# A change to a kernel

A Trainium2 kernel in Tile. Each change is traced through the code before it is run; then its result is given, and at the end why.

## The inputs

The reference program's inputs, by name, type and shape:

~~~text
L0_attn_x: float32 [4, 1024, 256]
L0_attn_wq: float32 [256, 256]
L0_attn_w_down: float32 [256, 128]
L0_attn_wk_up: float32 [128, 256]
L0_attn_wv_up: float32 [128, 256]
L0_attn_wo: float32 [256, 256]
L0_ffn_q_nw: float32 [255, 256]
L0_ffn_q_nb: float32 [255]
L0_ffn_q_w1: float32 [256, 256, 16]
L0_ffn_q_b1: float32 [256, 16]
L0_ffn_q_w2: float32 [256, 16, 256]
L0_ffn_q_b2: float32 [256, 256]
L0_ffn_k_nw: float32 [255, 256]
L0_ffn_k_nb: float32 [255]
L0_ffn_k_w1: float32 [256, 256, 16]
L0_ffn_k_b1: float32 [256, 16]
L0_ffn_k_w2: float32 [256, 16, 256]
L0_ffn_k_b2: float32 [256, 256]
L0_ffn_v_nw: float32 [255, 256]
L0_ffn_v_nb: float32 [255]
L0_ffn_v_w1: float32 [256, 256, 16]
L0_ffn_v_b1: float32 [256, 16]
L0_ffn_v_w2: float32 [256, 16, 256]
L0_ffn_v_b2: float32 [256, 256]
L0_ffn_f_nw: float32 [255, 256]
L0_ffn_f_nb: float32 [255]
L0_ffn_f_w1: float32 [256, 256, 16]
L0_ffn_f_b1: float32 [256, 16]
L0_ffn_f_w2: float32 [256, 16, 256]
L0_ffn_f_b2: float32 [256, 256]
~~~

## The kernel

This version passes the check below. Parts that the changes do not touch are left out, as marked.

~~~python
import math
from contextlib import ExitStack, contextmanager
from itertools import chain, islice
import numpy as np
import concourse.bacc as bacc
import concourse.bass as bass
import concourse.tile as tile
from concourse import mybir
from concourse._compat import with_exitstack
from concourse.bass_utils import run_bass_kernel_spmd
from concourse.bass_types import dram_disjoint_views
from concourse.masks import make_identity, make_upper_triangular
F32 = mybir.dt.float32
BF16 = mybir.dt.bfloat16
I32 = mybir.dt.int32
# ... lines 16 to 19 left out
DRAM = bass.MemoryType.DRAM
P = 128
B, T, E = 4, 1024, 256
NTOK = B * T
NT = NTOK // P
TPB = T // P
KC = E // P
DEPTH = 8
NODES = 2**DEPTH - 1
LEAVES = 2**DEPTH
LW = 16
EPB = P // LW
NBLK = LEAVES // EPB
BLK_LEVEL = 5
NGRP = (NTOK - NBLK) // P + NBLK
GCOL = 64
NSLOT = NGRP * P
FFFS = ("q", "k", "v", "f")
XW = E + 1
GT = 4
GTOK = GT * P
H = 16
HD = E // H
HPAD = 32
LAT = E // 2
PAGE = 64
NEG = -1.0e30
C_JC, C_G, C_B, C_N2, C_EID, C_PID = 0, 32, 96, 128, 256, 257
C_COLS = 258
def bc(ap, axis, n):
    v = ap.unsqueeze(axis)
    shape = list(v.shape)
    shape[axis] = n
    return v.to_broadcast(shape)
@with_exitstack
def macaron_kernel(ctx: ExitStack, tc: tile.TileContext, a: dict, out: bass.AP):
    nc = tc.nc
    const = ctx.enter_context(tc.tile_pool(name="const", bufs=1))
    resid = ctx.enter_context(tc.tile_pool(name="resid", bufs=1))
    dram = ctx.enter_context(tc.tile_pool(name="dram", bufs=1, space=DRAM))
    psum = {}
    @contextmanager
    def banks(pairs, singles, few=0):
        with ExitStack() as es:
            for key, bufs in (("two", pairs), ("big", singles), ("sm", few)):
                if bufs:
                    psum[key] = es.enter_context(
                        tc.tile_pool(name=f"p{key}", bufs=bufs, space=PSUM, reuse_waits="tile")
# ... lines 68 to 80 left out
    def sm(shape):
        return bank("sm", shape)
    xres = resid.tile([P, NT, E], F32, name="xres")
    moments = [resid.tile([P, NT, 2], F32, name=f"moments{i}") for i in range(2)]
    xn = None
# ... lines 86 to 91 left out
    cst = const.tile([P, C_COLS], F32, name="cst")
    nc.sync.dma_start(cst, a["cst"])
    pid = cst[:, C_PID : C_PID + 1]
# ... lines 95 to 103 left out
    with tc.tile_pool(name="nodes", bufs=2) as np_, banks(0, 8):
        nc.vector.memset(nwT[:, :, :, NODES:], 0.0)
        nc.vector.memset(thr, 0.0)
        for f, nm in enumerate(FFFS):
# ... lines 108 to 123 left out
        row = np_.tile([P, LEAVES], F32, name="row", bufs=1)
# ... lines 125 to 133 left out
        past = np_.tile([P, 2, DEPTH], F32, name="past", bufs=1)
# ... lines 135 to 165 left out
        for r in range(2):
# ... lines 167 to 175 left out
            nc.vector.tensor_scalar(
                by, row[:, : NBLK + 1], float(EPB), num[:, r : r + 1], ALU.mult, ALU.is_le
            )
            nc.vector.tensor_sub(leafs[:, r, :NBLK], by[:, :NBLK], by[:, 1:])
            nc.vector.tensor_copy(leafs[:, r, NBLK : NBLK + 1], num[:, r : r + 1])
            blk = np_.tile([P, 1], F32, name="blk")
# ... lines 182 to 193 stand in the diff
            rows.rearrange("(g p) c -> p g c", p=P), bc(zero[:, :width], 1, n // P)
        )
    def rows_moments(pool, dst, src):
        st = pool.tile([P, 6], F32, name="bn_st", tag="bn_st")
        nc.vector.bn_stats(st, src)
        nc.vector.bn_aggr(dst, st)
# ... lines 200 to 205 left out
        nc.scalar.activation(s, var, AF.Sqrt, scale=E / (E - 1.0))
# ... lines 207 to 212 left out
    def transposed(pool, src, nm, bufs=None):
        pt = sm([P, KC, P])
        for c in range(KC):
            nc.tensor.transpose(pt[:, c, :], src[:, c * P : (c + 1) * P], ident)
        dst = pool.tile([P, KC, P], F32, name=nm, tag=nm, bufs=bufs)
        nc.scalar.copy(dst, pt)
        return dst
    def x_of(t):
# ... lines 221 to 243 stand in the diff
                    nwT[:, c, f, r * P : (r + 1) * P],
                    xT[:, c, :],
                    start=(c == 0),
                    stop=(c == KC - 1),
# ... lines 248 to 256 stand in the diff
                    anc[:, r, lc * P : (lc + 1) * P],
                    bits[:, r, :],
                    start=(r == 0),
                    stop=(r == 1),
# ... lines 261 to 268 stand in the diff
                    hot[:, lc, i * P : (i + 1) * P],
                    leafs[:, lc, :],
# ... lines 271 to 282 stand in the diff
        before(0)
        for k in range(n + 3):
            for j in (k - 1, k - 3, k, k - 2):
                if 0 <= j < n:
                    if j == k:
                        live[k] = route(pool, f, k * GT, oh, acc, leaf)
# ... lines 289 to 291 left out
    def tiles_of(pool, n, most):
        m1 = pool.tile([P, NBLK, most], BF16, name="m1", tag="m1")
        nc.vector.tensor_tensor(
            m1, bc(n, 2, most), bc(cst[:, C_JC : C_JC + most], 1, NBLK), ALU.is_gt
        )
        ng = pool.tile([P, NBLK], F32, name="ng", tag="ng")
        nc.vector.tensor_reduce(ng, m1, AX.X, ALU.add)
        return ng
    def ends_of(pool, nm, ng, base):
        end = pool.tile([P, NBLK], F32, name=nm, tag=nm)
        onesf = cst[:, C_B + 1 : C_B + 2].to_broadcast([P, NBLK])
        nc.vector.tensor_tensor_scan(end, onesf, ng, base, ALU.mult, ALU.add)
        return end
    def counts(pool, acc, t):
        pc = sm([P, NBLK])
        nc.tensor.matmul(pc, ones, acc[:, t], start=True, stop=True)
# ... lines 308 to 327 stand in the diff
        for part, t0 in slot:
            if t0 == lo:
                nc.vector.tensor_copy(part, sf)
    def first_row(pool, end, ng):
        first = pool.tile([P, NBLK], F32, name="first", tag="first")
        nc.vector.tensor_sub(first, end, ng)
        nc.vector.tensor_scalar_mul(first, first, float(P))
        return first
    def ended(pool, gb, end, h):
        gs = slice(h * GCOL // 2, (h + 1) * GCOL // 2)
        m2 = pool.tile([P, GCOL // 2, NBLK], BF16, name="m2", tag="m1")
        nc.vector.tensor_tensor(
            m2, bc(cst[:, C_G : C_G + GCOL][:, gs], 2, NBLK), bc(end, 1, GCOL // 2), ALU.is_ge
        )
        nc.vector.tensor_reduce(gb[:, gs], m2, AX.X, ALU.add)
    def tile_blocks(gb, end, gblk, sel):
        nc.vector.tensor_scalar_min(gb, gb, float(NBLK - 1))
        nc.vector.tensor_copy(gblk[:, :NGRP], gb[:1, :NGRP])
        nc.vector.tensor_copy(gblk[:, NGRP:], end[:1, NBLK - 1 :])
        nc.vector.tensor_scalar(sel, gb[: 3 * NBLK, :], mod32[: 3 * NBLK], None, ALU.is_equal)
    def place(pool, oh, acc, slot, gblk, sel):
        ng = tiles_of(pool, counts(pool, acc, NT), NT)
        end = ends_of(pool, "gend", ng, 0.0)
        first = first_row(pool, end, ng)
        yield
        for h in range(2):
            ranks(pool, oh, acc, slot, h * NT // 2, (h + 1) * NT // 2, first)
            yield
        gb = pool.tile([P, GCOL], F32, name="gb", tag="gb")
        for h in range(2):
# ... lines 358 to 402 stand in the diff
                return part[:, t - t0 : t - t0 + 1]
    def scatter(f, slot, views, lo=0, hi=NT):
        for t in range(lo, hi):
            nc.gpsimd.indirect_dma_start(
                out=views[t],
                out_offset=bass.IndirectOffsetOnAxis(ap=slot_of(slot, t), axis=0),
                in_=row_of(f, t),
                in_offset=None,
            )
# ... lines 412 to 414 left out
        w2 = pool.tile([P, NBLK, E], F32, name=f"w2_{FFFS[f]}", tag="w2")
# ... lines 416 to 418 left out
    def load_part(pool, f, hf, c):
        raw = pool.tile([P, P, LW], F32, name=f"raw_{FFFS[f]}{hf}{c}", tag="raw", bufs=2)
        nc.sync.dma_start(raw, a[f"{FFFS[f]}_w1"][hf * P : (hf + 1) * P, c * P : (c + 1) * P])
        return raw
    def load_raw(pool, f):
        b1 = pool.tile([3 * NBLK, P], F32, name=f"b1_{FFFS[f]}", tag="b1")
        for k in range(3):
            nc.sync.dma_start(
                b1[k * NBLK : (k + 1) * NBLK, :],
# ... lines 428 to 440 stand in the diff
            dst = w1[:, c, hf * nb_half : (hf + 1) * nb_half, :].rearrange(
                "p b (e l) -> p l b e", l=LW
            )
            for l0 in range(0, LW, 4):
                pw = sm([P, 4, P])
# ... lines 446 to 452 stand in the diff
                if l0 + 4 == LW and k + 1 + len(raws) < len(PART):
                    raws.append(load_part(pool, f, *PART[k + 1 + len(raws)]))
                yield
    PRE = 4
    REGS = 16
    def spare_leaves(*what):
# ... lines 459 to 465 stand in the diff
        )
        with ExitStack() as es:
            for lo, hi in zip(SPARE, SPARE[1:]):
# ... lines 469 to 479 stand in the diff
            pa = sm([P, KC, P])
            for c in range(KC):
                nc.tensor.transpose(pa[:, c, :], xg[:, x0 + c * P : x0 + (c + 1) * P], ident)
            xT = pool.tile([P, KC, P], F32, name="xgT", tag="xgT", bufs=3)
            nc.vector.tensor_copy(xT, pa)
            return xT
        def hidden(g, xg, xT):
# ... lines 487 to 497 left out
            for c in range(KC):
                nc.tensor.matmul(
                    ph, xT[:, c, :], w1[:, c, bass.ds(blk[g], 1), :], start=(c == 0), stop=False
                )
            nc.tensor.matmul(
                ph, sel[:, g : g + 1].to_broadcast([3 * NBLK, P]), b1p, start=False, stop=True
            )
            hm = pool.tile([P, P], F32, name="hm", tag="hm", bufs=3)
# ... lines 506 to 511 stand in the diff
            nc.tensor.transpose(pt, hm, ident)
            hid = pool.tile([P, P], F32, name="hid", tag="hid", bufs=3)
            nc.scalar.activation(hid, pt, func)
            return hid
        def result(g, hid):
            po = sm([P, E])
# ... lines 518 to 524 stand in the diff
                rows[g + PRE] = load(g + PRE)
            if lo <= g - 4:
                result(g - 4, hids.pop(g - 4))
            if lo <= g - 1 < hi:
                hms[g - 1] = hidden(g - 1, rows.pop(g - 1), turned.pop(g - 1))
            if lo <= g < hi:
# ... lines 531 to 535 left out
    def fetch(pool, f, t, slot, bufs=3, tag=None):
        tag = f"y_{FFFS[f] if tag is None else tag}"
        y = pool.tile([P, E], F32, name=f"y_{FFFS[f]}", tag=tag, bufs=bufs)
        nc.gpsimd.indirect_dma_start(
            out=y,
            out_offset=None,
            in_=osrt[f],
            in_offset=bass.IndirectOffsetOnAxis(ap=slot_of(slot, t), axis=0),
        )
        return y
    def fetch_b2(pool, f, t, leaf, bufs=3, tag=None):
        tag = f"b2_{FFFS[f] if tag is None else tag}"
        b2 = pool.tile([P, E], F32, name=f"b2_{FFFS[f]}", tag=tag, bufs=bufs)
        nc.gpsimd.indirect_dma_start(
            out=b2,
            out_offset=None,
            in_=a[f"{FFFS[f]}_b2"],
# ... lines 553 to 559 stand in the diff
                nc.tensor.matmul(
                    ps[:, n0 : n0 + 512],
                    qT[:, c, i * P : (i + 1) * P],
                    kT[:, c, n0 : n0 + 512],
                    start=(c == 0),
                    stop=(c == KC - 1),
                )
# ... lines 567 to 573 stand in the diff
        return pr, rs
    def weigh(pool, vb, t, pr, rs):
        pT = pool.tile([P, TPB, P], F32, name="pT", tag="pT")
        hb = TPB // 2
        for h, copy in enumerate((nc.vector.tensor_copy, nc.scalar.copy)):
            pt = sm([P, hb, P])
            for j in range(hb):
                n0 = (h * hb + j) * P
                nc.tensor.transpose(pt[:, j, :], pr[:, n0 : n0 + P], ident)
            copy(pT[:, h * hb : (h + 1) * hb], pt)
        po = sm([P, E])
        for j in range(TPB):
            nc.tensor.matmul(po, pT[:, j, :], vb[:, j, :], start=(j == 0), stop=(j == TPB - 1))
        nc.vector.scalar_tensor_tensor(x_of(t), po, rs, x_of(t), ALU.mult, ALU.add)
    def ffn(first: bool, last: bool):
        nonlocal xn
        def drain(*gens):
            for g in gens:
                for _ in g:
                    pass
        def stage(es, name, bufs, side="left"):
            return es.enter_context(
                tc.tile_pool(name=name, bufs=bufs, side=side, reuse_waits="tile")
            )
        with ExitStack() as es:
            xn = stage(es, "xnp", 1).tile([P, NT, E + 2], F32, name="xn")
# ... lines 600 to 606 stand in the diff
                        for lo, hi in zip(lows, lows[1:])
                    ]
                )
                leaf.append(idx.tile([P, NT], I32, name=f"leaf_{nm}"))
                gblk.append(idx.tile([1, GCOL], I32, name=f"gblk_{nm}"))
                sel.append(idx.tile([3 * NBLK, GCOL], BF16, name=f"sel_{nm}"))
                b1p.append(idx.tile([3 * NBLK, P], BF16, name=f"b1p_{nm}"))
            def hots_of(pool, f, bufs):
                nm = FFFS[f]
                oh = pool.tile([P, NT, NBLK], BF16, name=f"oh_{nm}", tag="oh", bufs=bufs)
                acc = pool.tile([P, NT + 1, NBLK], BF16, name=f"acc_{nm}", tag="acc", bufs=bufs)
                nc.vector.memset(acc[:, 0], 0.0)
                return oh, acc
            def with_steps(main, *sides):
                side = chain(*sides)
                for _ in main:
                    next(side, None)
                drain(side)
            qs = ExitStack()
            with ExitStack() as ws, banks(0, 8):
                wp, lp = stage(ws, "w", 1), stage(ws, "leaves", 2)
# ... lines 628 to 634 stand in the diff
                    with ExitStack() as rt:
                        hp = stage(rt, "head", 2)
                        scale = None
                        if first:
                            mom = hp.tile([P, NT, 2], F32, name="mom", bufs=1)
# ... lines 640 to 642 left out
                        def norms(k):
# ... lines 644 to 657 left out
                            for i, t in enumerate(ts_):
                                nc.vector.tensor_scalar(
# ... lines 660 to 664 left out
                                    ALU.mult,
                                )
                        hot = hots_of(pp, 0, 2)
                        routes(hp, 0, *hot, leaf[0], norms)
# ... lines 669 to 693 stand in the diff
                            nonlocal w2
                            drain(islice(build, 3))
                            if k == 3:
                                w2 = load_second(nc.scalar, wp, 1)
                        routes(hp, 2, *hot, leaf[2], building)
                        drain(build)
                    raw2 = stage(hs, "raw2", 1)
                    what = tree(1, AF.Relu, w1, w2)
                    b1, ahead = load_raw(raw, 2)
                    ahead += [load_part(raw2, 2, *p) for p in PART[2:]]
# ... lines 704 to 712 stand in the diff
                qTs = [head.tile([P, KC, T], F32, name=f"qT{n}") for n in range(2)]
                kTs = [head.tile([P, KC, T], F32, name=f"kT{n}") for n in range(2)]
                def turned(pool, f, t, dst, bufs=3, tag=None):
                    y = fetch(pool, f, t, slot[f], bufs, tag)
                    b2 = fetch_b2(pool, f, t, leaf[f], bufs, tag)
                    yield
                    nc.vector.tensor_add(y, y, b2)
                    pt = sm([P, KC, P])
# ... lines 721 to 723 left out
                def coming():
                    live = []
                    for f, b, dst in ((1, 0, kTs), (0, 0, qTs), (1, 1, kTs)):
                        for i in range(TPB):
# ... lines 728 to 731 left out
                            if len(live) > 2:
                                drain(live.pop(0))
                            yield
                    drain(*live)
                what = tree(2, AF.Relu, w1, w2)
                with_steps(leaves(*what), coming())
                spare_leaves(*what)
# ... lines 739 to 749 stand in the diff
                    vb = ap.tile([P, TPB, E], F32, name="vb", tag="vb")
                    ready[b] = qTs[b % 2], kTs[b % 2], vb
                    late = []
                    for i in range(TPB):
                        t, n = b * TPB + i, slice(i * P, (i + 1) * P)
                        now = [value(vb, t, i)]
                        if b >= 2:
                            now.append(turned(ap, 1, t, kTs[b % 2][:, :, n]))
                        if b >= 1:
                            now.append(turned(ap, 0, t, qTs[b % 2][:, :, n]))
                        for g in now:
                            next(g)
                        drain(*late)
# ... lines 763 to 846 stand in the diff
        MROW, PROW = HD, HD + 1
        with ExitStack() as es:
            es.enter_context(banks(0, 6, 2))
            wp = es.enter_context(tc.tile_pool(name="aw", bufs=1, reuse_waits="tile"))
            ap = es.enter_context(tc.tile_pool(name="mla", bufs=2, reuse_waits="tile"))
            wq = wp.tile([P, KC, E], F32, name="wq_sb")
# ... lines 853 to 894 left out
            def heads_out(src):
                pt = sm([P, H // 4, P])
                for hg in range(H // 4):
                    nc.tensor.transpose(
                        pt[:, hg, :],
                        src[:, 4 * hg : 4 * hg + 4, :].rearrange("p h d -> p (h d)"),
                        ident,
                    )
# ... lines 903 to 911 stand in the diff
                if i == 0:
                    qTs[b] = ap.tile([P, H // 4, T], F32, name="qTh", tag="qTh")
                    kTs[b] = ap.tile([P, H // 4, T], F32, name="kTh", tag="kTh")
                z = ap.tile([P, E], F32, name="z", tag="z")
                nc.vector.tensor_scalar(
                    z, xres[:, t, :], mv[:, t, 0:1], rstd[:, t : t + 1], ALU.subtract, ALU.mult
# ... lines 918 to 981 left out
                pT = ap.tile([P, 2, QN], F32, name="pTh", tag="pTh", bufs=5)
# ... lines 983 to 996 left out
            def weigh(b, hg, qb, j, pTs, acc):
                off = max(0, (j - QB * qb) * P)
                for pair in range(2):
                    for u in range(2):
                        r = HPAD * (2 * pair + u)
                        nc.tensor.matmul(
                            acc[r : r + HPAD, off:],
                            vpads[b % 2][:, j, 4 * hg + 2 * pair + u, :],
                            pTs[pair][:, u, off:],
                            start=(j == 0),
                            stop=(j == QB * qb + QB - 1),
                        )
# ... lines 1009 to 1038 left out
            UNIT, LAG = 12, 10
# ... lines 1040 to 1061 left out
            urgent, ways_out = [], iter(())
            acc, behind = None, None
            prep, made = chain(*[prepare(0, i) for i in range(TPB)]), 0
            for n in range(len(units) * UNIT + LAG):
                first = n < UNIT
# ... lines 1067 to 1072 stand in the diff
                    if first:
                        made += sum(1 for _ in islice(prep, max(0, 5 * s[2] + 6 - made)))
                if n >= LAG:
                    m = n - LAG
                    w = (*units[m // UNIT], *ways[m % UNIT])
                pTs = [None, None]
                for wave in range(2):
                    if w:
                        pTs[1 - wave] = weights(*w, 1 - wave)
                    if s:
# ... lines 1083 to 1088 stand in the diff
                            if j == 0:
                                acc = sm([P, QN])
                            weigh(b, hg, qb, j, pTb, acc)
                            if j == QB * qb + QB - 1:
                                urgent.append(level(b, hg, qb, acc))
# ... lines 1094 to 1123 left out
    ffn(first=True, last=False)
    attention()
    ffn(first=False, last=True)
def _constants():
    p = np.arange(P, dtype=np.float32)[:, None]
    cst = np.zeros((P, C_COLS), np.float32)
# ... lines 1130 to 1158 left out
~~~

## The check

Each version is built for the chip and then run in the instruction-level simulator with its race detector on. The run must end, and the outputs must be finite and agree with the reference within bounds. A version can fail by a data race, a semaphore race, a deadlock, NaN or inf, wrong values, a read of memory that it has not written, or a refusal by the build. The simulator fills memory that was never written with NaN and refuses most reads of bytes that still belong to an earlier tile. Tile gives a tile its slot at its first write; tiles of one tag take their slots in the order in which the code first writes them, while other ready work may be reordered; a deadlock over slots is found when the kernel is built. The race detector takes semaphore waits and drains, with what follows from them, as order. Queue order serves between TensorE's matmuls and transposes, except in the row-tile case below; on another engine it does not order a compute instruction's write after an earlier compute instruction's read, whatever the distance. It also counts as data races, when nothing orders them, two engines on one PSUM bank and 32-partition quadrant, reads included; two matmuls from different row tiles of one tiling mode into one bank and quadrant; and two Pool instructions in which different Q7 cores both read or both write the same 16 partitions, the cores being counted from each operand's start partition. A wait on an engine's compute instruction covers its earlier compute instructions. Most reads of SBUF or PSUM bytes last written under another tensor's name are refused, padding included.

## Change 1, to the kernel above

~~~diff
--- before.py
+++ after.py
@@ -182,12 +182,14 @@
             nc.vector.tensor_reduce(blk, by, AX.X, ALU.add)
             nc.vector.tensor_scalar(blk, blk, -float(EPB), float(EPB), ALU.mult, ALU.add)
             nc.vector.tensor_add(leafs[:, r, NBLK + 1 :], blk, num[:, r : r + 1])
-    xs = [dram.tile([NSLOT, XW], F32, name=f"xs_{n}") for n in range(2)] * 2
+    xs = [dram.tile([NSLOT, XW], F32, name=f"xs_{n}") for n in range(2)]
     osrt = [dram.tile([NSLOT, E], F32, name=f"os_{nm}") for nm in FFFS[:3]]
-    osrt.append(osrt[0])
+    xs += [xs[0], dram.tile([NSLOT, XW + 1], F32, name="xs_f")]
+    ytok = dram.tile([NTOK, E], F32, name="ytok")
     SPARE = (48, 53, 58, NGRP)
-    zero = const.tile([P, XW], F32, name="zero")
-    nc.vector.memset(zero, 0.0)
+    zero = const.tile([P, XW + 1], F32, name="zero")
+    nc.vector.memset(zero[:, :XW], 0.0)
+    nc.vector.tensor_scalar_add(zero[:, XW:], pid, float(NTOK))
     def clear(queue, rows):
         n, width = rows.shape
         queue.dma_start(
@@ -221,23 +223,24 @@
         return xn[:, t, 1 : 1 + E]
     def row_of(f, t):
         lo = 1 - f % 2
-        return xn[:, t, lo : lo + XW]
+        return xn[:, t, lo : lo + XW + (f == 3)]
     def leaf_col(f):
         return 0 if f % 2 else E + 1
-    def route(pool, f, t, oh, acc, leaf):
-        xT = pool.tile([P, KC, GTOK], F32, name="xT", tag="xT")
-        for i in range(0, GT, 2):
+    def route(pool, f, t, oh, acc, leaf, n=GT):
+        xT = pool.tile([P, KC, GTOK], F32, name="xT", tag="xT")[:, :, : n * P]
+        for i in range(0, n, 2):
+            m = min(2, n - i)
             pt = sm([P, KC, 2 * P])
-            for k in range(2):
+            for k in range(m):
                 for c in range(KC):
                     nc.tensor.transpose(
                         pt[:, c, k * P : (k + 1) * P], x_of(t + i + k)[:, c * P : (c + 1) * P], ident
                     )
-            nc.scalar.copy(xT[:, :, i * P : (i + 2) * P], pt)
+            nc.scalar.copy(xT[:, :, i * P : (i + m) * P], pt[:, :, : m * P])
         yield
-        bits = pool.tile([P, 2, GTOK], BF16, name="bits", tag="bits")
+        bits = pool.tile([P, 2, GTOK], BF16, name="bits", tag="bits")[:, :, : n * P]
         for r in range(2):
-            pl = sm([P, GTOK])
+            pl = sm([P, n * P])
             for c in range(KC):
                 nc.tensor.matmul(
                     pl,
@@ -248,9 +251,9 @@
                 )
             nc.vector.tensor_scalar(bits[:, r, :], pl, thr[:, f, r : r + 1], None, ALU.is_gt)
         yield
-        hot = pool.tile([P, 2, GTOK], BF16, name="hot", tag="hot")
+        hot = pool.tile([P, 2, GTOK], BF16, name="hot", tag="hot")[:, :, : n * P]
         for lc in range(2):
-            ps = sm([P, GTOK])
+            ps = sm([P, n * P])
             for r in range(2):
                 nc.tensor.matmul(
                     ps,
@@ -261,8 +264,8 @@
                 )
             nc.scalar.activation(hot[:, lc, :], ps, AF.Relu, bias=oneb[:, lc : lc + 1])
         yield
-        pr = sm([P, GT, NBLK + 2])
-        for i in range(GT):
+        pr = sm([P, n, NBLK + 2])
+        for i in range(n):
             for lc in range(2):
                 nc.tensor.matmul(
                     pr[:, i, :],
@@ -271,12 +274,12 @@
                     start=(lc == 0),
                     stop=(lc == 1),
                 )
-        nc.vector.tensor_copy(oh[:, t : t + GT, :], pr[:, :, :NBLK])
-        for i in range(t, t + GT):
+        nc.vector.tensor_copy(oh[:, t : t + n, :], pr[:, :, :NBLK])
+        for i in range(t, t + n):
             nc.vector.tensor_tensor(acc[:, i + 1], acc[:, i], oh[:, i], ALU.add)
-        nc.vector.tensor_copy(leaf[:, t : t + GT], pr[:, :, NBLK])
+        nc.vector.tensor_copy(leaf[:, t : t + n], pr[:, :, NBLK])
         lc = leaf_col(f)
-        nc.vector.tensor_copy(xn[:, t : t + GT, lc : lc + 1], pr[:, :, NBLK + 1 :])
+        nc.vector.tensor_copy(xn[:, t : t + n, lc : lc + 1], pr[:, :, NBLK + 1 :])
     def routes(pool, f, oh, acc, leaf, before):
         n = NT // GT
         live = {}
@@ -308,20 +311,18 @@
         cnt = pool.tile([P, NBLK], F32, name="cnt", tag="cnt")
         nc.vector.tensor_copy(cnt, pc)
         return cnt
-    def ranks(pool, oh, acc, slot, lo, hi, first, second=None):
+    def ranks(pool, oh, acc, slot, lo, hi, first, skips=()):
         n, ts_ = hi - lo, slice(lo, hi)
         pr = sm([P, n, NBLK])
         nc.tensor.matmul(pr, tri, oh[:, ts_, :], start=True, stop=False)
         nc.tensor.matmul(pr, ones, acc[:, ts_, :], start=False, stop=True)
         row = pool.tile([P, n, NBLK], F32, name="row", tag="row")
-        if second:
+        nc.vector.tensor_tensor(row, pr, bc(first, 1, n), ALU.add)
+        for start, skip in skips:
             past = pool.tile([P, n, NBLK], F32, name="past", tag="past")
-            nc.vector.tensor_tensor(past, pr, bc(second[0], 1, n), ALU.is_ge)
-            nc.vector.tensor_tensor(past, past, bc(second[1], 1, n), ALU.mult)
-            nc.vector.tensor_tensor(row, pr, past, ALU.add)
-            nc.vector.tensor_tensor(row, row, bc(first, 1, n), ALU.add)
-        else:
-            nc.vector.tensor_tensor(row, pr, bc(first, 1, n), ALU.add)
+            nc.vector.tensor_tensor(past, pr, bc(start, 1, n), ALU.is_ge)
+            nc.vector.tensor_tensor(past, past, bc(skip, 1, n), ALU.mult)
+            nc.vector.tensor_tensor(row, row, past, ALU.add)
         nc.vector.tensor_tensor(row, row, oh[:, ts_, :], ALU.mult)
         sf = pool.tile([P, n], F32, name="sf", tag="sf", bufs=2)
         nc.vector.tensor_reduce(sf, row, AX.X, ALU.add)
@@ -358,45 +359,57 @@
             ended(pool, gb, end, h)
             yield
         tile_blocks(gb, end, gblk, sel)
-    EARLY = NT - TPB
-    def place_early(pool, oh, acc, slot):
-        ng = tiles_of(pool, counts(pool, acc, EARLY), EARLY)
-        end = ends_of(pool, "gend", ng, 0.0)
-        first = first_row(pool, end, ng)
-        full = pool.tile([P, NBLK], F32, name="full", tag="full")
-        nc.vector.tensor_scalar_mul(full, ng, float(P))
-        yield
-        for lo in range(0, EARLY, NT // 2):
-            ranks(pool, oh, acc, slot, lo, min(lo + NT // 2, EARLY), first)
+    RUNS = (0, NT - TPB, NT - GT, NT)
+    def in_runs(pool, oh, acc, slot, gblk, sel):
+        gb = pool.tile([P, GCOL], F32, name="gb", tag="gb")
+        ends, full, skips = [], None, []
+        def small(nm, k):
+            return pool.tile([P, NBLK], F32, name=f"{nm}{k}", tag=f"{nm}{k}")
+        def run(k):
+            nonlocal full
+            lo, hi = RUNS[k : k + 2]
+            cnt = counts(pool, acc, hi)
+            if k:
+                nc.vector.tensor_sub(cnt, cnt, full)
+            ng = tiles_of(pool, cnt, hi - lo)
+            end = ends_of(pool, f"gend{k}", ng, ends[-1][:, NBLK - 1 :] if k else 0.0)
+            first = small("first", k)
+            nc.vector.tensor_sub(first, end, ng)
+            nc.vector.tensor_scalar_mul(first, first, float(P))
+            if k:
+                nc.vector.tensor_sub(first, first, full)
+                skip = small("skip", k)
+                nc.vector.tensor_sub(skip, first, firsts[-1])
+                skips.append((full, skip))
+            firsts.append(first)
+            ends.append(end)
             yield
-        gb = pool.tile([P, GCOL], F32, name="gb", tag="gb")
-        for h in range(2):
-            ended(pool, gb, end, h)
-            yield
-        past = pool.tile([P, GCOL], F32, name="gb_past", tag="gb_past")
-        nc.vector.tensor_scalar(
-            past, cst[:, C_G : C_G + GCOL], end[:, NBLK - 1 :], -float(NBLK), ALU.is_ge, ALU.mult
-        )
-        nc.vector.tensor_add(gb, gb, past)
-        return end, first, full, gb
-    def place_late(pool, oh, acc, slot, gblk, sel, end, first, full, gb):
-        cnt = counts(pool, acc, NT)
-        nc.vector.tensor_sub(cnt, cnt, full)
-        ng = tiles_of(pool, cnt, TPB)
-        more = ends_of(pool, "gend2", ng, end[:, NBLK - 1 :])
-        skip = pool.tile([P, NBLK], F32, name="skip", tag="skip")
-        nc.vector.tensor_sub(skip, more, ng)
-        nc.vector.tensor_scalar_mul(skip, skip, float(P))
-        nc.vector.tensor_sub(skip, skip, first)
-        nc.vector.tensor_sub(skip, skip, full)
-        yield
-        ranks(pool, oh, acc, slot, EARLY, NT, first, (full, skip))
-        yield
-        gb2 = pool.tile([P, GCOL], F32, name="gb2", tag="gb2")
-        for h in range(2):
-            ended(pool, gb2, more, h)
-        nc.vector.tensor_add(gb, gb, gb2)
-        tile_blocks(gb, more, gblk, sel)
+            for t in range(lo, hi, NT // 2):
+                ranks(pool, oh, acc, slot, t, min(t + NT // 2, hi), firsts[0], skips)
+                yield
+            if k + 2 < len(RUNS):
+                now = small("full", k)
+                nc.vector.tensor_scalar_mul(now, ng, float(P))
+                if k:
+                    nc.vector.tensor_add(now, now, full)
+                full = now
+                past = pool.tile([P, GCOL], F32, name="gb_past", tag="gb_past")
+                nc.vector.tensor_scalar(
+                    past, cst[:, C_G : C_G + GCOL], end[:, NBLK - 1 :], -float(NBLK),
+                    ALU.is_ge, ALU.mult,
+                )
+            to = pool.tile([P, GCOL], F32, name="gb2", tag="gb2") if k else gb
+            for h in range(2):
+                ended(pool, to, end, h)
+                yield
+            if k:
+                nc.vector.tensor_add(gb, gb, to)
+            if k + 2 < len(RUNS):
+                nc.vector.tensor_add(gb, gb, past)
+            else:
+                tile_blocks(gb, end, gblk, sel)
+        firsts = []
+        return run
     def slot_of(slot, t):
         for part, t0 in slot:
             if t0 <= t < t0 + part.shape[1]:
@@ -428,13 +441,14 @@
                 a[f"{FFFS[f]}_b1"].rearrange("(b e) l -> b (e l)", e=EPB),
             )
         return b1, [load_part(pool, f, *p) for p in PART[:2]]
-    def load_first(pool, f, w1, b1p, b1, raws):
+    def split_b1(b1p, b1):
         nc.vector.tensor_copy(b1p, b1)
         for k in range(1, 3):
             for q in range(k, 3):
                 one = slice(q * NBLK, (q + 1) * NBLK)
                 nc.vector.tensor_sub(b1[one], b1[one], b1p[one])
                 nc.vector.tensor_copy(b1p[one], b1[one])
+    def load_first(pool, f, w1, raws, on_both=True):
         nb_half = P // EPB
         for k, (hf, c) in enumerate(PART):
             raw = raws.pop(0)
@@ -446,7 +460,7 @@
                 for l in range(4):
                     nc.tensor.transpose(pw[:, l, :], raw[:, :, l0 + l], ident)
                 src = pw.rearrange("p l (b e) -> p l b e", e=EPB)
-                if l0 % 8:
+                if l0 % 8 and on_both:
                     nc.vector.tensor_copy(dst[:, l0 : l0 + 4], src)
                 else:
                     nc.scalar.copy(dst[:, l0 : l0 + 4], src)
@@ -459,7 +473,10 @@
         f, gblk = what[1], what[6]
         _, (used,) = nc.values_load_multi_w_load_instructions(
             gblk[:, NGRP : NGRP + 1],
-            engines=[getattr(mybir.EngineType, e) for e in ("PE", "DVE", "Activation", "SP")],
+            engines=[
+                getattr(mybir.EngineType, e)
+                for e in ("PE", "DVE", "Activation", "SP", *(("Pool",) if f == 3 else ()))
+            ],
             min_val=0,
             max_val=NGRP,
             skip_runtime_bounds_check_because="the blocks' tiles are at most 63",
@@ -469,11 +486,12 @@
                 es.enter_context(tc.If(used > lo))
                 for _ in leaves(*what, lo, hi):
                     pass
-    def leaves(pool, f, w1, w2, b1p, sel, gblk, func, lo=0, hi=SPARE[0]):
+    def leaves(pool, f, w1, w2, b1p, sel, gblk, func, places, lo=0, hi=SPARE[0]):
         x0, lf = (1, 0) if f % 2 else (0, E)
-        blk = {}
+        blk, tok = {}, {}
         def load(g):
-            xg = pool.tile([P, XW], F32, name="xg", tag="xg", bufs=PRE + 2)
+            width = xs[f].shape[1]
+            xg = pool.tile([P, width], F32, name="xg", tag="xg", bufs=PRE + 2)
             nc.sync.dma_start(xg, xs[f][g * P : (g + 1) * P, :])
             return xg
         def turn(xg):
@@ -506,6 +524,9 @@
             nc.vector.scalar_tensor_tensor(
                 hm, eid, xg[:, lf : lf + 1], ph, ALU.is_equal, ALU.mult
             )
+            if f == 3:
+                tok[g] = pool.tile([P, 1], I32, name="tok", tag="tok", bufs=6)
+                nc.vector.tensor_copy(tok[g], xg[:, XW:])
             return hm
         def active(hm):
             pt = sm([P, P])
@@ -518,7 +539,17 @@
             nc.tensor.matmul(po, hid, w2[:, bass.ds(blk.pop(g), 1), :], start=True, stop=True)
             og = pool.tile([P, E], F32, name="og", tag="og", bufs=4)
             nc.scalar.copy(og, po)
-            nc.sync.dma_start(osrt[f][g * P : (g + 1) * P, :], og)
+            if f == 3:
+                nc.gpsimd.indirect_dma_start(
+                    out=places[g],
+                    out_offset=bass.IndirectOffsetOnAxis(ap=tok.pop(g), axis=0),
+                    in_=og,
+                    in_offset=None,
+                    bounds_check=NTOK - 1,
+                    oob_is_err=False,
+                )
+            else:
+                nc.sync.dma_start(osrt[f][g * P : (g + 1) * P, :], og)
         rows, turned, hms, hids = {}, {}, {}, {}
         for g in range(lo - PRE, hi + 4):
             if g + PRE < hi:
@@ -553,7 +584,7 @@
             in_offset=bass.IndirectOffsetOnAxis(ap=leaf[:, t : t + 1], axis=0),
         )
         return b2
-    def score(pool, qT, kT, i):
+    def score(pool, qT, kT, i, to=None):
         ps = two([P, T])
         for n0 in range(0, T, 512):
             for c in range(KC):
@@ -567,7 +598,7 @@
         mx = pool.tile([P, 1], F32, name="mx", tag="mx")
         nc.vector.tensor_reduce(mx, ps, AX.X, ALU.max)
         nc.vector.tensor_scalar_mul(mx, mx, -1.0 / math.sqrt(E))
-        pr = pool.tile([P, T], F32, name="pr", tag="pr")
+        pr = to or pool.tile([P, T], F32, name="pr", tag="pr")
         rs = pool.tile([P, 1], F32, name="rs", tag="rs")
         nc.scalar.activation(pr, ps, AF.Exp, bias=mx, scale=1.0 / math.sqrt(E), accum_out=rs)
         nc.vector.reciprocal(rs, rs)
@@ -600,7 +631,7 @@
             idx = stage(es, "idx", 1)
             slot, leaf, gblk, sel, b1p = [], [], [], [], []
             for nm in FFFS:
-                lows = (0, NT // 2, EARLY, NT) if nm == "f" else (0, NT // 2, NT)
+                lows = (0, NT // 2, *RUNS[1:]) if nm == "f" else (0, NT // 2, NT)
                 slot.append(
                     [
                         (idx.tile([P, hi - lo], I32, name=f"slot_{nm}{lo}"), lo)
@@ -628,7 +659,7 @@
                 def w1_of(f):
                     return wp.tile([P, KC, NBLK, P], F32, name=f"w1_{FFFS[f]}", tag="w1")
                 def tree(f, func, w1, w2):
-                    return lp, f, w1, w2, b1p[f], sel[f], gblk[f], func
+                    return lp, f, w1, w2, b1p[f], sel[f], gblk[f], func, None
                 with ExitStack() as hs, ExitStack() as rs:
                     raw = stage(rs, "raw", 1, "right")
                     pp = stage(hs, "place", 1)
@@ -669,25 +700,30 @@
                         if first:
                             clear(nc.sync, xs[0])
                             count = hot[1][:, NT, :1].to_broadcast([P, XW])
-                            nc.vector.tensor_scalar_mul(zero, count, 0.0)
-                            clear(nc.scalar, xs[1])
-                            for o in osrt[:3]:
-                                clear(nc.scalar, o[SPARE[0] * P :])
+                            nc.vector.tensor_scalar_mul(zero[:, :XW], count, 0.0)
                         w1 = w1_of(0)
-                        build = load_first(raw, 0, w1, b1p[0], *load_raw(raw, 0))
+                        b1, ahead = load_raw(raw, 0)
+                        split_b1(b1p[0], b1)
+                        build = load_first(raw, 0, w1, ahead)
                         w2 = load_second(nc.sync, wp, 0)
                         drain(place(pp, *hot, slot[0], gblk[0], sel[0]))
                         scatter(0, slot[0], views_of(0))
                         hot = hots_of(pp, 1, 2)
                         routes(hp, 1, *hot, leaf[1], lambda k: drain(islice(build, 3)))
                         drain(build)
+                        if first:
+                            for rows in (xs[1], osrt[0][SPARE[0] * P :]):
+                                clear(nc.sync, rows)
                         what = tree(0, AF.Relu, w1, w2)
-                        ahead = load_raw(raw, 1)
+                        b1, ahead = load_raw(raw, 1)
                         with_steps(leaves(*what), place(pp, *hot, slot[1], gblk[1], sel[1]))
                         scatter(1, slot[1], views_of(1))
                         spare_leaves(*what)
+                        if first:
+                            clear(nc.sync, osrt[1][SPARE[0] * P :])
                         w1 = w1_of(1)
-                        build = load_first(raw, 1, w1, b1p[1], *ahead)
+                        split_b1(b1p[1], b1)
+                        build = load_first(raw, 1, w1, ahead)
                         hot = hots_of(pp, 2, 2)
                         w2 = None
                         def building(k):
@@ -704,9 +740,12 @@
                     with_steps(leaves(*what), place(pp, *hot, slot[2], gblk[2], sel[2]))
                     scatter(2, slot[2], views_of(2))
                     spare_leaves(*what)
+                    if first:
+                        clear(nc.sync, osrt[2][SPARE[0] * P :])
                     w1 = w1_of(2)
                     w2 = load_second(nc.scalar, wp, 2)
-                    drain(load_first(raw, 2, w1, b1p[2], b1, ahead))
+                    split_b1(b1p[2], b1)
+                    drain(load_first(raw, 2, w1, ahead))
                 hot_f = hots_of(stage(es, "hot_f", 1, "right"), 3, 1)
                 early = stage(ws, "early", 2)
                 head = stage(qs, "qk", 1, "right")
@@ -739,11 +778,12 @@
             rs = ExitStack()
             raw, pf, rp = stage(rs, "raw_f", 1), stage(rs, "place_e", 1), stage(rs, "route_f", 2)
             b1, raws = load_raw(raw, 3)
+            clear(nc.sync, xs[3])
             with qs, ExitStack() as ats, banks(2, 4):
                 ap = stage(ats, "attn", 2)
                 ready = {}
                 def value(vb, t, i):
-                    y, b2 = fetch(ap, 2, t, slot[2]), fetch_b2(ap, 2, t, leaf[2])
+                    y, b2 = fetch(ap, 2, t, slot[2]), fetch_b2(ap, 2, t, leaf[2], 2)
                     yield
                     nc.vector.tensor_add(vb[:, i, :], y, b2)
                 def gather(b):
@@ -763,84 +803,126 @@
                         late = now
                         yield
                     drain(*late)
+                def settle(t):
+                    b2 = fetch_b2(pf, 3, t, leaf[3], bufs=2)
+                    yield
+                    for add in (x_of(t), b2):
+                        nc.vector.scalar_tensor_tensor(
+                            xres[:, t, :], add, 0.5, xres[:, t, :], ALU.mult, ALU.add
+                        )
                 values = gather(0)
-                next(values)
                 views = views_of(3)
-                late, placed = None, None
-                paths, side = [], iter(())
-                def placing():
-                    nonlocal placed
-                    placed = yield from place_early(pf, *hot_f, slot[3])
-                    for t in range(EARLY):
+                placing = in_runs(pf, *hot_f, slot[3], gblk[3], sel[3])
+                nc.vector.tensor_scalar_add(
+                    xn[:, :, E + 1], cst[:, C_JC : C_JC + NT], pid
+                )
+                def placed(k):
+                    steps = placing(k)
+                    for t in range(RUNS[k], RUNS[k + 1], NT // 2):
+                        next(steps)
+                        yield
+                    next(steps)
+                    yield
+                    for t in range(RUNS[k], RUNS[k + 1]):
                         scatter(3, slot[3], views, t, t + 1)
-                        if t % 6 == 5:
+                        if t % GT == GT - 1:
                             yield
+                    yield from steps
+                scored, paths, side, settling = [], [], iter(()), []
+                def use():
+                    t, *what = scored.pop(0)
+                    weigh(ap, what[0], t, *what[1:])
+                    for path in paths:
+                        for _ in range(1 + (t // TPB == B - 1)):
+                            next(path, None)
+                    n = {NT - 2: GT - 1, NT - 1: 1}.get(t, GT if t % GT == GT - 1 else 0)
+                    if n:
+                        paths.append(route(rp, 3, t - n + 1, *hot_f, leaf[3], n))
                 for b in range(B):
                     ahead = gather(b + 1) if b + 1 < B else iter(())
-                    qT, kT, vb = ready.pop(b)
+                    qT, kT, vb = ready.pop(b) if b else (qTs[0], kTs[0], None)
                     for i in range(TPB):
-                        now = b * TPB + i, vb, *score(ap, qT, kT, i)
+                        s = b * TPB + i
+                        if b == 0 and i == 0:
+                            next(values)
+                            vb = ready.pop(0)[2]
+                        to = rp.tile([P, T], F32, name="pr", tag="xT") if s in (2, 3) else None
+                        scored.append((s, vb, *score(ap, qT, kT, i, to)))
+                        if s == 0:
+                            drain(values)
                         if b or i > 1:
                             next(ahead, None)
-                        elif i:
-                            drain(values)
-                        if late:
-                            t, v, *pr = late
-                            weigh(ap, v, t, *pr)
-                            for path in paths:
-                                for _ in range(1 + (b == B - 1)):
-                                    next(path, None)
-                            if t % GT == GT - 1:
-                                paths.append(route(rp, 3, t - GT + 1, *hot_f, leaf[3]))
-                        late = now
+                        if b and i == 0:
+                            next(ahead, None)
+                        if s >= 3:
+                            while len(scored) > 1:
+                                use()
+                                if s == 3:
+                                    next(ahead, None)
                         if b == B - 1:
                             if i == 3:
-                                side = placing()
+                                side = placed(0)
+                            elif i == TPB - 2:
+                                side = chain(side, placed(1))
                             drain(islice(side, 3))
+                        if s >= 12:
+                            for t in (s - 12,) if b < B - 1 else (2 * s - 36, 2 * s - 35):
+                                settling.append(settle(t))
+                                next(settling[-1])
+                                if len(settling) > 2:
+                                    drain(settling.pop(0))
                     drain(ahead)
-                t, v, *pr = late
-                weigh(ap, v, t, *pr)
-                drain(side, *paths)
+                use()
+                drain(side, *paths[:-1], *settling)
             with ExitStack() as fs, banks(0, 8):
                 wp, more = stage(fs, "w_f", 1, "right"), stage(rs, "raw2_f", 1)
                 raws += [load_part(more, 3, *p) for p in PART[2:]]
                 w1 = wp.tile([P, KC, NBLK, P], F32, name="w1_f", tag="w1")
-                build = load_first(raw, 3, w1, b1p[3], b1, raws)
+                build = load_first(raw, 3, w1, raws, False)
                 w2 = load_second(nc.scalar, wp, 3)
-                for _ in route(rp, 3, t - GT + 1, *hot_f, leaf[3]):
+                for _ in paths[-1]:
                     drain(islice(build, 1))
-                late = place_late(pf, *hot_f, slot[3], gblk[3], sel[3], *placed)
+                late = placing(2)
                 next(late)
-                drain(islice(build, 3))
+                drain(islice(build, 4))
                 next(late)
-                scatter(3, slot[3], views, EARLY)
-                drain(late, build)
+                scatter(3, slot[3], views, RUNS[2])
+                drain(build, late)
+                split_b1(b1p[3], b1)
+                rest = [settle(t) for t in range(NT - GT, NT)]
+                for n, g in enumerate(rest):
+                    next(g)
+                    if n > 1:
+                        drain(rest[n - 2])
+                drain(*rest)
                 rs.close()
-                lp, ep = stage(fs, "leaves_f", 2), stage(fs, "end", 2)
+                lp = stage(fs, "leaves_f", 2)
                 tc.no_sync_barrier()
-                def settle():
-                    for t in range(NT):
-                        b2 = fetch_b2(ep, 3, t, leaf[3], bufs=4)
-                        yield
-                        for add in (x_of(t), b2):
-                            nc.vector.scalar_tensor_tensor(
-                                xres[:, t, :], add, 0.5, xres[:, t, :], ALU.mult, ALU.add
-                            )
-                        yield
-                what = lp, 3, w1, w2, b1p[3], sel[3], gblk[3], AF.Gelu
-                with_steps(leaves(*what), settle())
+                what = lp, 3, w1, w2, b1p[3], sel[3], gblk[3], AF.Gelu, dram_disjoint_views(ytok, NGRP)
+                for _ in leaves(*what):
+                    pass
                 spare_leaves(*what)
-                for t in range(NT):
-                    y = fetch(ep, 3, t, slot[3], bufs=4)
-                    nc.vector.scalar_tensor_tensor(
-                        xres[:, t, :], y, 0.5, xres[:, t, :], ALU.mult, ALU.add
-                    )
-                    if last:
-                        nc.sync.dma_start(
-                            out[t // TPB, (t % TPB) * P : (t % TPB + 1) * P, :], xres[:, t, :]
+            if last:
+                with ExitStack() as fs:
+                    ep = stage(fs, "end", 3)
+                    for c in range(NT // GT):
+                        ts_ = slice(c * GT, (c + 1) * GT)
+                        arrive(ep, c)
+                        nc.scalar.dma_start(
+                            out[c * GT // TPB, c * GT % TPB * P : (c * GT % TPB + GT) * P, :].rearrange(
+                                "(i p) e -> p i e", p=P
+                            ),
+                            xres[:, ts_, :],
                         )
-                    else:
-                        rows_moments(ep, moments[0][:, t, :], xres[:, t, :])
+    def arrive(pool, c, tag="y", bufs=None):
+        ts_ = slice(c * GT, (c + 1) * GT)
+        y = pool.tile([P, GT, E], F32, name="y", tag=tag, bufs=bufs)
+        nc.sync.dma_start(
+            y, ytok[c * GTOK : (c + 1) * GTOK, :].rearrange("(i p) e -> p i e", p=P)
+        )
+        nc.vector.scalar_tensor_tensor(
+            xres[:, ts_, :], y, 0.5, xres[:, ts_, :], ALU.mult, ALU.add
+        )
     def attention():
         QB = 4
         QN = QB * P
@@ -903,9 +985,23 @@
                 return pt
             mv = moments[0]
             rstd = wp.tile([P, NT], F32, name="rstd")
-            nc.vector.tensor_scalar_add(rstd, mv[:, :, 1], 1e-5)
-            nc.scalar.activation(rstd, rstd, AF.Sqrt)
-            nc.vector.reciprocal(rstd, rstd)
+            def factor(lo, hi):
+                r = rstd[:, lo:hi]
+                nc.vector.tensor_scalar_add(r, mv[:, lo:hi, 1], 1e-5)
+                nc.scalar.activation(r, r, AF.Sqrt)
+                nc.vector.reciprocal(r, r)
+            def arriving():
+                for c in range(NT // GT):
+                    arrive(ap, c, "pTh", 5)
+                    yield
+                    for t in range(c * GT, (c + 1) * GT):
+                        rows_moments(ap, mv[:, t, :], xres[:, t, :])
+                        if t % 2:
+                            yield
+            come = arriving()
+            for _ in islice(come, 3 * TPB // GT):
+                pass
+            factor(0, TPB)
             qTs, kTs = {}, {}
             def prepare(b, i):
                 v, t = vpads[b % 2], b * TPB + i
@@ -1067,6 +1163,10 @@
                 if n % (4 * UNIT) == LAG + 1 and n // (4 * UNIT) + 1 < B:
                     b = n // (4 * UNIT) + 1
                     prep = chain(*[prepare(b, i) for i in range(TPB)])
+                if n == LAG - 1:
+                    for _ in come:
+                        pass
+                    factor(TPB, NT)
                 s = w = None
                 if n < len(units) * UNIT:
                     s = (*units[n // UNIT], *(by_tile if first else by_width)[n % UNIT])
@@ -1083,6 +1183,7 @@
                         largest(*s, wave)
                     if first:
                         made += sum(1 for _ in islice(prep, 3 if s[2] < QB else 2))
+                        next(come, None)
                     if wave == 0:
                         if behind:
                             (b, hg, qb, j), pTb = behind
~~~

### Trace

1. Hunks in order.
- `xs` gains `xs_f` [8064, 258]; `osrt` drops to three; new DRAM `ytok` [4096, 256]; `zero` widens to 258 columns, the last holding `pid + NTOK`.
- `row_of(3)` takes 258 columns; `route` takes `n` tiles.
- `ranks` takes a list of skips; `in_runs` with `RUNS = (0, 24, 28, 32)` replaces the early/late pair.
- `split_b1` leaves `load_first`; `on_both` is added.
- `leaves` gets `places`, `tok` and a Pool scatter into `ytok`; `spare_leaves` adds Pool for f = 3.
- `score` takes `to`; `slot_f` is cut at 0, 16, 24, 28; the clears move.
- The FFN attention loop is rewritten with `use`, `placed` and `settle`; the tail reads `ytok` through `arrive`.
- `attention` receives `ytok`, forms moments and splits `factor`.

2. Columns of `xn`. `row_of(3, t)` is `xn[:, t, 0:258]`: leaf 0, x 1..256, token 257. Column 257 was the leaf column of f = 0 and 2. `scatter(2, ...)` is written before `tensor_scalar_add(xn[:, :, E + 1], cst[:, C_JC : C_JC + NT], pid)`, so that write is a tracked WAR. `tiles_of` counts columns below n, so `C_JC` must hold 128j; the value is 128t + pid. Both sides have shape [128, 32]. Closed.

3. Could a padding row scatter junk? `clear(nc.sync, xs[3])` runs in both FFN calls, so slots stale from the first call go. It is written before any `scatter(3, ...)`. A cleared row has token 4096 + p, and `bounds_check=NTOK - 1` with `oob_is_err=False` skips it. `tensor_scalar_mul(zero[:, :XW], count, 0.0)` spares the last column. Integers up to 4223 are exact in fp32. Every real token has one slot, so all 4096 rows of `ytok` are written once, with no repeated index within one DMA.

4. Do the other clears precede their data? `xs[1]` and the tail of `osrt[0]` are cleared before `leaves` of f = 0 and before `scatter(1)`. `osrt[1]` is cleared before `tree(1, ...)`, and `osrt[2]` before `tree(2, ...)`. No `osrt[3]` remains: `fetch` for f = 3 is gone and the store branches on `f == 3`. Closed.

5. `route` with n = 3: i = 0 has m = 2; i = 2 has m = 1, fills `pt[:, :, :P]` and copies exactly that to `xT[:, :, 256:384]`. `pl`, `ps` and `bits` are 384 wide. With n = 1, `acc[:, 32]` follows from `acc[:, 31]`, written by route(28, 3), which `drain(side, *paths[:-1], ...)` finishes first. Closed.

6. Rank arithmetic. Run 1: `first1 = 128*(end1-ng1) - full0` and skip = first1 - first0, so rank r ≥ full0 lands at 128*start1 + r - full0. Run 2 adds first2 - first1 from full01 on, which telescopes. Tiles per block stay ceil(n/128), so NGRP = 63 holds. `gb`: past a run's end the count is 32 - 32 = 0 and the next run adds its own; after the last run it is clamped to 31. `full0`, `full1`, `gend0..2` have separate tags, so earlier tiles survive in the one-slot pool. `firsts` is bound before `run` is started.

7. Is `acc` ready for each run? After s = 3, `use` handles t = s-1. Route 20..23 is appended at s = 24, gets two steps at s = 25 and two at 26, and is done; `placed(0)` starts at s = 27. `placed(0)` has 2+1+6+2 = 11 yields: 3 at each of s = 27, 28, 29, two at s = 30, and the third step there enters `placed(1)`. Route 24..27 is appended at s = 28 and gets 2+2 steps at 29 and 30, inside `use`, before `side`. So `counts(pool, acc, 28)` follows its writer with no iteration to spare, but it follows. For k = 1 the two `next(steps)` reach past the single `ranks`, so slots 24..27 exist before the scatter. Run 2: two `next(late)` likewise, then `scatter(..., RUNS[2])`.

8. `settle`: s = 12..23 gives t = 0..11; s = 24..31 gives 12..27; `rest` gives 28..31. All 32 appear once. Leaf 16 is needed at s = 26 and its route ends at s = 24; leaf 24 at s = 30, route ended in the same iteration's `use`. x is final by then. The sum matches the old xres + 0.5x + 0.5b2, with 0.5y in `arrive`.

9. Slots of `b2_f`: `next(settling[-1])` runs with three entries, `bufs=2`. Does the third fetch deadlock? It waits for the adds of t-2, traced just after it. Those adds need only b2(t-2), `xn` and `xres`, nothing from b2(t). As ready work may be reordered, no cycle.

10. Four scores are live at s = 3. `pr` of s = 2, 3 sits in `route_f` tag `xT`, 4096 bytes, equal to [2, 512] fp32, two slots; the first route `xT` is written at s = 5, after both weighs in the text. `rs` however has two slots in `ap`: the Exp of s = 2 waits for weigh(0). weigh(0) needs `pr0`, `vb0`, `pT` and single banks. Between stand only `turned` transposes of tile 8, which do not need score 2. The `two` pairs held by scores 2 and 3 are not used by weigh(0). It costs overlap, not progress.

11. `vb`: at s = 8 two `next(ahead)` write `vb2[:, 0]` before weigh(7) in the text, while `vb0` holds that slot. weigh(7) depends on score 7, `vb0` and single banks; the preceding `turned` banks are freed by copies that do not touch `vb2`. kTs[0] and qTs[0] are rewritten after score(7). No cycle. `b2_v` at two: late plus now is two. gather(1) gets 6 + 3 steps, enough for its eight.

12. `leaves` for f = 3: `xg` [128, 258], `tok` from `xg[:, XW:]`, fp32 to int32 on DVE, legal. `tok` lives from hidden (iteration g+1) to result (g+4), inside six slots. The scatter issues from Pool, as the Trainium skill's DMA page assigns indirect transfers; the conditional blocks include Pool. `what[6]` is still `gblk`; `places` has 63 views, g ≤ 62.

13. `split_b1` is traced for each f before its leaves; for f = 3 before `rs.close()` releases `b1`. All `load_first` callers match the new signature.

14. Attention: `arriving` yields three times per c, so six steps cover c = 0, 1 and moments 0..7, all that `factor(0, 8)` reads. `y` [4, 256] fp32 is 4096 bytes, as is `pTh`. The rest is exhausted at n = 9, with `factor(8, 32)`, before `prep` of batch 1 at n = 11. `ytok` reads follow the disjoint-view writes as `xs` reads follow theirs. The second FFN's writes come after these reads. The output slices: c = 1 gives out[0, 512:1024]; c = 7 gives out[3, 512:1024].

15. Space: `place_e` gains two KiB of `b2_f` and some 128-byte tiles, `ap` loses one KiB of `b2_v`, `past` shrinks. The total cannot be formed from the printed lines.

16. Nothing found is a fault. The riskiest access is `counts(pool, acc, 28)` at s = 30, closed by the two steps per `use` from `1 + (t // TPB == B - 1)`. The residual risks are slot cycles in steps 9 to 11, where none was found, and SBUF space. The forecast is that the version passes.

Verdict before the run: it passes the check (chance of passing: 77 in 100).

### Result

The version passed the check.

## Why change 1 passed

A near version failed with a data race:

~~~text
RaceCondition: Single-core race (core 0)
WRITE(ytok_264) without proper synchronization with prior op WRITE(ytok_264) that updates DMASW0_49 to 720, but this WRITE only waited on DMASW0_49 >= 704. Both are SDMA packets (numbered per (queue, engine) ring, over the whole run, in the order their producers registered them): prior is packet #352 on SWDGE queue 0 (qPoolDynamic) engine 10; current is packet #353 on SWDGE queue 0 (qPoolDynamic) engine 10: same ring (engine 10), but no packet from #352 up to (not including) #353 carries DMB or WB, and a bit on the later packet itself orders nothing before it. Remedy: DMB or WB on the earlier  [cut]
[cut]
~~~

From that version to this one:

~~~diff
--- before.py
+++ after.py
@@ -186,5 +186,5 @@
     osrt = [dram.tile([NSLOT, E], F32, name=f"os_{nm}") for nm in FFFS[:3]]
     xs += [xs[0], dram.tile([NSLOT, XW + 1], F32, name="xs_f")]
-    ytok = dram.tile([NTOK + P, E], F32, name="ytok")
+    ytok = dram.tile([NTOK, E], F32, name="ytok")
     SPARE = (48, 53, 58, NGRP)
     zero = const.tile([P, XW + 1], F32, name="zero")
@@ -546,4 +546,6 @@
                     in_=og,
                     in_offset=None,
+                    bounds_check=NTOK - 1,
+                    oob_is_err=False,
                 )
             else:
~~~

The most fragile access is the new scatter by token number. `places` comes from `dram_disjoint_views(ytok, NGRP)`, so Tile puts no order for `ytok` between the scatters of different g. That is sound only if no two of them that nothing else orders write the same row.

Real tokens meet this: each has one slot, so each row 0..4095 is written once. Padding rows do not. `clear(nc.sync, xs[3])` puts token 4096 + p at partition p of every cleared tile, so two tiles with the same padding partition name the same row. `bounds_check=NTOK - 1` with `oob_is_err=False` drops these writes.

The near version had neither argument and gave `ytok` NTOK + P rows, so the padding rows landed in rows 4096..4223. Its message reports WRITE against WRITE on `ytok_264`. The later write waited for `DMASW0_49 >= 704` where 720 was needed, one DMA's 16 short, and packets #352 and #353 are neighbours on one ring. The message names no instructions, but only the leaf scatters write `ytok` and real rows are written once, so the pair must be two leaf scatters with padding at the same partition.

The deciding rule comes from the message: sharing a ring does not order two writes. The Trainium skill's DMA page agrees that two DMAs through one engine are unordered without a semaphore wait. `arrive` reads only rows below 4096, so no printed code reads the raced rows; the near version was not run on a chip.

The trace in hindsight. Step 3 decided it: it traced the cleared token 4096 + p to `bounds_check=NTOK - 1` and found that all real rows are written once. It asked about junk and repeats "within one DMA", and did not say that padding of different tiles would collide between unordered scatters, which is the near version's race. Step 16 then ranked `counts(pool, acc, 28)` as riskiest instead.

The recounts hold: 11 yields in `placed(0)`, 9 steps for `gather(1)`, 18 remaining yields of `arriving` used by n = 0..8.

The pass settles the slot cycles of steps 9 to 11 and the space left open in step 15. Step 2 inferred the contents of `C_JC` from `tiles_of`, since `_constants` is left out; step 14 assumed the order of `ytok` reads after view writes.

To carry over. When a scatter through disjoint DRAM views takes its rows from data, check that padding rows of different tiles cannot name the same row, or that a bounds check drops them; sharing a DMA ring does not order the writes.
